# A change to a kernel

A Trainium2 kernel in raw Bass. Each change is traced through the code before it is run; then its result is given, and at the end why.

## The inputs

The reference program's inputs, by name, type and shape:

~~~text
x: float32 [6250, 256]
src: int32 [200000]
dst: int32 [200000]
L0_gnn_W_qkv: float32 [256, 768]
L0_gnn_W_o: float32 [256, 256]
L0_gnn_ln1_g: float32 [256]
L0_gnn_ln1_b: float32 [256]
L0_gnn_W_i: float32 [256, 1024]
L0_gnn_W_out2: float32 [1024, 256]
L0_gnn_ln2_g: float32 [256]
L0_gnn_ln2_b: float32 [256]
L0_ffn_sW1: float32 [256, 256]
L0_ffn_sb1: float32 [256]
L0_ffn_sW2: float32 [256, 128]
L0_ffn_sb2: float32 [128]
L0_ffn_sW3: float32 [128, 256]
L0_ffn_sb3: float32 [256]
L0_ffn_eW1: float32 [4, 256, 128]
L0_ffn_eb1: float32 [4, 128]
L0_ffn_eW2: float32 [4, 128, 64]
L0_ffn_eb2: float32 [4, 64]
L0_ffn_eW3: float32 [4, 64, 256]
L0_ffn_eb3: float32 [4, 256]
L0_ffn_gW: float32 [256, 4]
L0_ffn_gb: float32 [4]
~~~

## The kernel

This version passes the check below. Parts that the changes do not touch are left out, as marked.

~~~python
import concourse.bass as bass
from concourse import mybir
from contextlib import ExitStack
F32, BF16, I32 = mybir.dt.float32, mybir.dt.bfloat16, mybir.dt.int32
ALU, ACT, AX = mybir.AluOpType, mybir.ActivationFunctionType, mybir.AxisListType
class Shape:
    def __init__(s, nodes, edges, dim, heads):
        s.P = 128
        s.V, s.E, s.D, s.H = nodes, edges, dim, heads
        s.HD = dim // heads
        s.BLK = -(-nodes // s.P)
        s.TAIL = nodes - (s.BLK - 1) * s.P
        s.G = 8
        s.EC = -(-edges // s.P)
        s.EC = -(-s.EC // (4 * s.G)) * 4 * s.G
        s.GROUPS = s.EC // s.G
# ... lines 17 to 19 left out
        rows = -(-(edges + s.SL * nodes) // s.SL)
# ... lines 21 to 24 left out
        s.NT = 2
        s.TN = max(n for n in range(1, s.P + 1) if nodes % (s.NT * n) == 0)
# ... lines 27 to 29 left out
def build_prepare(nc, S, K, x, src, dst, w_qkv):
    P, D = S.P, S.D
    with ExitStack() as ctx:
        def sb(name, shape, dt):
            return ctx.enter_context(nc.sbuf_tensor(f"prep_{name}", shape, dt))
        def pb(name, shape, dt):
            return ctx.enter_context(nc.psum_tensor(f"prep_{name}", shape, dt))
        def sem(name):
            return K.stack.enter_context(nc.semaphore(f"prep_{name}"))
# ... lines 39 to 42 left out
        stats = sb("stats", [P, 2, 6], F32)
        mv = sb("mv", [P, 2, 2], F32)
        std = sb("std", [P, 2, 1], F32)
        rstd = sb("rstd", [P, 2, 1], F32)
        eps = sb("eps", [P, 1], F32)
# ... lines 48 to 55 stand in the diff
        kv_ps = pb("kv_ps", [P, 2 * D], F32)
        q_ps = pb("q_ps", [P, D], F32)
        deg_ps = pb("deg_ps", [P, S.BLK], F32)
        src_in, dst_in, w_in = sem("src_in"), sem("dst_in"), sem("w_in")
        x_in = [sem("x_in0"), sem("x_in1")]
        const, filled, tables = sem("const"), sem("filled"), sem("tables")
        lohi = sem("lohi")
# ... lines 63 to 73 stand in the diff
            step(1, 1, P, True)
            step(2, 0, P, False)
            step(3, 1, P, False)
            with engine.Fori(2, S.BLK // 2) as i:
                step(2 * i, 0, P, False)
                step(2 * i + 1, 1, P, False)
            step(S.BLK - 1, 0, S.TAIL, False)
        @block.sync
        def _(sp):
# ... lines 83 to 97 left out
            def step(t, b, n, first):
                if not first:
                    sp.wait_ge(hn, t - 1)
                    sp.sem_inc(turns_sp, 1)
                sp.dma_start(xt[0:n, b, :], x[bass.ds(t * P, n), :]).then_inc(x_in[b], 16)
# ... lines 103 to 106 left out
        def _(pool):
# ... lines 108 to 111 left out
            nc.gpsimd.iota(K.iota_i[:], pattern=[[1, P]], base=0, channel_multiplier=0).then_inc(const, 1)
            nc.gpsimd.memset(K.ident[:], 0.0).then_inc(const, 1)
            nc.gpsimd.memset(K.before[:], 1.0).then_inc(const, 1)
            nc.gpsimd.memset(K.is_node[:], 1.0).then_inc(const, 1)
            nc.gpsimd.memset(eps[:], 1e-5).then_inc(const, 1)
            pool.wait_ge(const, 5)
            nc.gpsimd.affine_select(out=K.ident[:], in_=K.ident[:], compare_op=ALU.not_equal, fill=1.0, base=0,
                                    pattern=[[-1, P]], channel_multiplier=1).then_inc(const, 1)
            nc.gpsimd.affine_select(out=K.before[:], in_=K.before[:], compare_op=ALU.is_gt, fill=0.0, base=0,
                                    pattern=[[1, P]], channel_multiplier=-1).then_inc(const, 1)
            nc.gpsimd.affine_select(out=K.is_node[:], in_=K.is_node[:], compare_op=ALU.is_gt, fill=0.0, base=S.V,
                                    pattern=[[-P, S.BLK]], channel_multiplier=-1).then_inc(const, 1)
            pool.wait_ge(const, 8)
            nc.gpsimd.tensor_copy(K.ident_b[:], K.ident[:]).then_inc(const, 1)
# ... lines 126 to 131 stand in the diff
            nc.vector.tensor_single_scalar(part_i[:], src_i[:], P - 1, ALU.bitwise_and).then_inc(lohi, 1)
            dve.wait_ge(lohi, 1)
            nc.vector.tensor_copy(K.lo[:, 0:S.EC], part_i[:]).then_inc(lohi, 1)
            dve.wait_ge(lohi, 2)
            nc.vector.tensor_single_scalar(part_i[:], src_i[:], 7, ALU.arith_shift_right).then_inc(lohi, 1)
            dve.wait_ge(lohi, 3)
            nc.vector.tensor_copy(K.hi[:, 0:S.EC], part_i[:]).then_inc(lohi, 1)
            nc.vector.tensor_scalar(K.pad[:], src_i[:], float(S.V), S.NOWHERE, ALU.is_ge, ALU.mult).then_inc(lohi, 1)
# ... lines 140 to 146 stand in the diff
                dve.wait_ge(bn, t + 1)
                dve.sem_inc(turns, 1)
# ... lines 149 to 164 stand in the diff
                        dve.wait_ge(rs, t + 1)
                        if not first:
                            dve.wait_ge(stored[b], (t - b) * 24)
                            dve.wait_ge(tr, t - 1)
                        nc.vector.tensor_scalar(ht[0:n, b, :], xt[0:n, b, :], mv[0:n, b, 0:1], rstd[0:n, b, :],
                                                ALU.subtract, ALU.mult).then_inc(hn, 1)
                    if j == 2 and not (first and b == 0):
                        take_kv(t - 1, 1 - b, P, first or (isinstance(t, int) and t == 2))
            def take_kv(t, b, n, first):
                dve.wait_ge(mm, t + 1)
                if not first:
                    dve.wait_ge(stored[b], (t - b) * 24)
                nc.vector.tensor_copy(qkv[0:n, b, D:3 * D], kv_ps[0:n, :]).then_inc(kvd, 1)
            tiles(dve, step)
            take_kv(S.BLK - 1, 0, S.TAIL, False)
            dve.wait_ge(counted, S.GROUPS)
# ... lines 181 to 187 stand in the diff
                    act.wait_ge(stored[b], (t - b) * 24)
                nc.scalar.activation(qkv[0:n, b, 0:D], q_ps[0:n, :], ACT.Copy,
                                     scale=float(S.HD) ** -0.5).then_inc(qd, 1)
                rows = bass.ds(t * P, n)
# ... lines 192 to 194 left out
            def store_kv(t, b, n):
                act.wait_ge(kvd, t + 1)
                act.dma_start(K.kv_dram[bass.ds(t * P, n), :], qkv[0:n, b, D:3 * D]).then_inc(stored[b], 16)
            def step(t, b, n, first):
                act.wait_ge(mvd, t + 1)
                nc.scalar.activation(std[0:n, b, :], mv[0:n, b, 1:2], ACT.Sqrt, bias=eps[0:n, :]).then_inc(sq, 1)
                one_before = not (first and b == 0)
                if one_before:
                    take_q(t - 1, 1 - b, P, first or (isinstance(t, int) and t == 2))
# ... lines 204 to 208 left out
            take_q(S.BLK - 1, 0, S.TAIL, False)
            store_kv(S.BLK - 1, 0, S.TAIL)
            act.wait_ge(stored[0], 48 * ((S.BLK + 1) // 2))
            act.wait_ge(stored[1], 48 * (S.BLK // 2))
# ... lines 213 to 228 stand in the diff
                    if j == 2:
                        pe.wait_ge(hn, t + 1)
                        if not (first and b == 0):
                            pe.wait_ge(hTd, t)
# ... lines 233 to 237 left out
                if not (first and b == 0):
# ... lines 239 to 248 left out
def build_rows(nc, S, K):
    P = S.P
    with ExitStack() as ctx:
        def sb(name, shape, dt):
            return ctx.enter_context(nc.sbuf_tensor(f"rows_{name}", shape, dt))
        def pb(name, shape, dt):
            return ctx.enter_context(nc.psum_tensor(f"rows_{name}", shape, dt))
        def sem(name):
            return K.stack.enter_context(nc.semaphore(f"rows_{name}"))
        di = sb("di", [P, S.BLK], I32)
        rows = sb("rows", [P, S.BLK], F32)
        ones = sb("ones", [P, S.RT], F32)
        total = sb("total", [P, S.BLK], F32)
        upto = sb("upto", [P, S.BLK], F32)
        base = sb("base", [P, 1], F32)
        start = sb("start", [P, S.BLK], F32)
        target = sb("target", [P, S.BLK], F32)
        target_i = sb("target_i", [P, S.BLK], I32)
# ... lines 267 to 270 left out
        total_ps = pb("total_ps", [P, S.BLK], F32)
        below_ps = pb("below_ps", [P, S.BLK], F32)
        base_ps = pb("base_ps", [P, 1], F32)
        d, pm, ld, st, sc = sem("d"), sem("pm"), sem("ld"), sem("st"), sem("sc")
        row_counts, targets, cums, flags, nodes = (sem(n) for n in ("row_counts", "targets", "cums", "flags", "nodes"))
        block = ctx.enter_context(nc.Block())
        @block.vector
        def _(dve):
            n = [0]
            def then(ins):
                n[0] += 1
                ins.then_inc(d, 1)
                dve.wait_ge(d, n[0])
            then(nc.vector.memset(ones[:], 1.0))
            then(nc.vector.tensor_single_scalar(di[:], K.degree[:], float(S.SL - 1), ALU.add))
            then(nc.vector.tensor_single_scalar(di[:], di[:], 3, ALU.arith_shift_right))
            then(nc.vector.tensor_single_scalar(rows[:], di[:], 1.0, ALU.max))
            then(nc.vector.tensor_tensor(rows[:], rows[:], K.is_node[:], ALU.mult))
            dve.sem_inc(row_counts, 1)
            dve.wait_ge(pm, 1)
            then(nc.vector.tensor_copy(total[:], total_ps[:]))
            then(nc.vector.tensor_tensor_scan(upto[:], ones[:, 0:S.BLK], total[:], 0.0, ALU.mult, ALU.add))
            then(nc.vector.tensor_tensor(start[:], upto[:], total[:], ALU.subtract))
            then(nc.vector.tensor_tensor(start[:], below_ps[:], start[:], ALU.add))
            then(nc.vector.tensor_single_scalar(K.pointer[:, 1, S.G, :], start[:], float(S.SL), ALU.mult))
            then(nc.vector.tensor_scalar(target[:], K.is_node[:], -S.NOWHERE, S.NOWHERE, ALU.mult, ALU.add))
            nc.vector.tensor_tensor(target_i[:], target[:], start[:], ALU.add).then_inc(targets, 1)
            dve.wait_ge(ld, 16)
            nc.vector.tensor_tensor_scan(cum[:], ones[:], mark[:], 0.0, ALU.mult, ALU.add).then_inc(cums, 1)
            nc.vector.tensor_single_scalar(flag[:], mark[:], S.NEG, ALU.mult).then_inc(flags, 1)
            dve.wait_ge(pm, 2)
            then(nc.vector.tensor_copy(base[:], base_ps[:]))
            nc.vector.tensor_scalar(node[:], cum[:], base[:], -1.0, ALU.add, ALU.add).then_inc(nodes, 1)
        @block.tensor
        def _(pe):
            pe.wait_ge(row_counts, 1)
            nc.tensor.matmul(total_ps[:], ones[:, 0:P], rows[:], start=True, stop=True)
# ... lines 308 to 311 left out
        def _(pool):
            pool.wait_ge(targets, 1)
            for c in range(S.BLK):
                pool.indirect_dma_start(
                    out=K.mark_table, out_offset=bass.IndirectOffsetOnAxis(ap=target_i[:, c:c + 1], axis=0),
                    in_=ones[:, 0:1], in_offset=None, bounds_check=S.ROWS - 1, oob_is_err=False).then_inc(sc, 16)
            pool.wait_ge(sc, 16 * S.BLK)
        @block.sync
        def _(sp):
            sp.wait_ge(sc, 16 * S.BLK)
# ... lines 322 to 326 left out
            sp.wait_ge(nodes, 1)
            sp.dma_start(K.node_table.rearrange("(p c) -> p c", p=P), node[:]).then_inc(st, 16)
            sp.wait_ge(st, 48)
def build_slots(nc, S, K):
    P, G, HALF = S.P, S.G, S.G // 2
    with ExitStack() as ctx:
        def sb(name, shape, dt):
            return ctx.enter_context(nc.sbuf_tensor(f"slots_{name}", shape, dt))
        def pb(name, shape, dt):
            return ctx.enter_context(nc.psum_tensor(f"slots_{name}", shape, dt))
        def sem(name):
            return K.stack.enter_context(nc.semaphore(f"slots_{name}"))
        hi1 = sb("hi1", [P, 2, G, S.BLK], BF16)
        lo1 = sb("lo1", [P, 2, G, P], BF16)
# ... lines 341 to 343 left out
        picked = sb("picked", [P, G, S.BLK], F32)
# ... lines 345 to 347 left out
        loT_ps = [pb(f"loT_ps{h}", [P, HALF, P], BF16) for h in range(2)]
        same_ps = [pb(f"same_ps{h}", [P, HALF, P], F32) for h in range(2)]
        run_ps = [pb(f"run_ps{h}", [P, HALF, S.BLK], F32) for h in range(2)]
# ... lines 351 to 372 left out
        def _(dve):
            def one_hots(g, b, first, col):
                if not first:
                    dve.wait_ge(looked, 2 * g - 2)
                nc.vector.tensor_tensor(
                    hi1[:, b], K.iota_b[:, 0:S.BLK].unsqueeze(1).to_broadcast([P, G, S.BLK]),
                    K.hi[:, col].unsqueeze(2).to_broadcast([P, G, S.BLK]), ALU.is_equal).then_inc(onehots, 1)
                nc.vector.tensor_tensor(
                    lo1[:, b], K.iota_b[:].unsqueeze(1).to_broadcast([P, G, P]),
                    K.lo[:, col].unsqueeze(2).to_broadcast([P, G, P]), ALU.is_equal).then_inc(onehots, 1)
            one_hots(0, 0, True, slice(0, G))
            def step(g, b, first):
                for h in range(2):
# ... lines 386 to 391 left out
                    nc.vector.tensor_tensor(K.pointer[:, b, 1 + h * HALF:1 + (h + 1) * HALF, :], run_ps[h][:],
                                            before.unsqueeze(1).to_broadcast([P, HALF, S.BLK]),
                                            ALU.add).then_inc(moved, 1)
                for h in range(2):
# ... lines 396 to 398 left out
                    nc.vector.tensor_tensor(same[:, h * HALF:(h + 1) * HALF, :], same_ps[h][:],
                                            K.before_b[:].unsqueeze(1).to_broadcast([P, HALF, P]),
                                            ALU.mult).then_inc(masked, 1)
                one_hots(g + 1, 1 - b, first and b == 0, bass.ds((g + 1) * G, G))
                for c in range(G):
# ... lines 404 to 406 left out
                    nc.vector.tensor_tensor_reduce(out=picked[:, c, :], in0=at_ps[c // HALF][:, c % HALF, :],
                                                   in1=hi1[:, b, c, :], scale=1.0, scalar=0.0, op0=ALU.mult,
                                                   op1=ALU.add, accum_out=slot_f[:, b, c:c + 1]).then_inc(picks, 1)
# ... lines 410 to 412 left out
                nc.vector.tensor_tensor(slot_i[:, b, :], slot_f[:, b, :], K.pad[:, bass.ds(g * G, G)],
                                        ALU.add).then_inc(slots, 1)
            groups(dve, step)
        @block.tensor
        def _(pe):
# ... lines 418 to 465 left out
        def _(act):
            def step(g, b, first):
                for h in range(2):
                    part = slice(h * HALF, (h + 1) * HALF)
# ... lines 470 to 472 left out
                    nc.scalar.activation(loT_b[:, part, :], loT_ps[h][:], ACT.Copy).then_inc(loT_ok, 1)
                    nc.scalar.activation(loT_f[:, part, :], loT_ps[h][:], ACT.Copy).then_inc(loT_ok, 1)
                if not first:
                    act.wait_ge(scattered[b], (g - b) * 8 * G)
                nc.scalar.activation(dst_s[:, b, :], K.dst_i[:, bass.ds(g * G, G)], ACT.Copy).then_inc(dsts, 1)
            groups(act, step)
        @block.gpsimd
        def _(pool):
# ... lines 481 to 490 left out
            pool.wait_ge(scattered[0], 8 * G * S.GROUPS)
            pool.wait_ge(scattered[1], 8 * G * S.GROUPS)
def build_attention(nc, S, K):
    P, D, H, SL, NB, MB, T = S.P, S.D, S.H, S.SL, S.NB, S.MB, S.RT
    GATHERS = 16 * (SL + 1)
    with ExitStack() as ctx:
        def sb(name, shape, dt):
            return ctx.enter_context(nc.sbuf_tensor(f"att_{name}", shape, dt))
        def pb(name, shape, dt):
            return ctx.enter_context(nc.psum_tensor(f"att_{name}", shape, dt))
        def sem(name):
            return K.stack.enter_context(nc.semaphore(f"att_{name}"))
# ... lines 503 to 574 left out
        def _(sp):
# ... lines 576 to 595 left out
        def _(pool):
# ... lines 597 to 623 left out
        def _(dve):
# ... lines 625 to 632 left out
            def weigh(i, u):
# ... lines 634 to 636 left out
                nc.vector.tensor_tensor(ev[u % 2][:].rearrange("p s (h c) -> p s h c", h=H),
                                        kv[b][:, :, D:2 * D].rearrange("p s (h c) -> p s h c", h=H),
                                        e[:, b].unsqueeze(3).to_broadcast([P, SL, H, S.HD]),
                                        ALU.mult).then_inc(weighted, 1)
# ... lines 641 to 645 left out
            def step(i, u):
# ... lines 647 to 651 left out
                nc.vector.tensor_tensor(prod[:], kv[b][:, :, 0:D], q[b][:].unsqueeze(1).to_broadcast([P, SL, D]),
                                        ALU.mult).then_inc(multiplied, 1)
# ... lines 654 to 665 left out
                nc.vector.tensor_tensor(score[:, b], raw[:], absent[:].unsqueeze(2).to_broadcast([P, SL, H]),
                                        ALU.add).then_inc(scored, 1)
# ... lines 668 to 684 left out
                nc.vector.tensor_tensor_scan(upto[:, b, :], flags[:, u, 0:P], maxT_ps[:], upto[:, pb_, P - 1:P],
                                             ALU.add, ALU.max).then_inc(scanned, 1)
                dve.wait_ge(scanned, 2 * t + 1)
                nc.vector.tensor_tensor_scan(top[:, b, ::-1], flags[:, u, P:0:-1], upto[:, b, ::-1], S.NEG,
                                             ALU.add, ALU.max).then_inc(scanned, 1)
# ... lines 690 to 701 left out
        def _(pe):
# ... lines 703 to 742 left out
        def _(act):
# ... lines 744 to 750 left out
            def place(i, u):
# ... lines 752 to 756 left out
                nc.scalar.activation(K.attT[:, :, bass.ds(n0 + 1, P - 1)], att_ps[u % 2][:, :, 1:P], ACT.Copy)
                nc.scalar.activation(K.denT[:, bass.ds(n0 + 1, P - 1)], den_ps[u % 2][:, 1:P], ACT.Copy).then_inc(placed, 1)
                act.wait_ge(columns, 2 * t + 2)
                for k in range(2):
                    nc.scalar.activation(K.attT[:, k, bass.ds(n0, 1)], K.attT[:, k, bass.ds(n0, 1)], ACT.Identity,
                                         bias=new_att[:, k:k + 1], scale=fadeT[:, b, k:k + 1]).then_inc(placed, 1)
                nc.scalar.activation(K.denT[:, bass.ds(n0, 1)], K.denT[:, bass.ds(n0, 1)], ACT.Identity,
                                     bias=new_den[:], scale=fade[:, b:b + 1]).then_inc(placed, 1)
# ... lines 765 to 779 left out
def build_dense(nc, S, K, A, out):
    P, D, H = S.P, S.D, S.H
    TN, NT = S.TN, S.NT
    N = TN * NT
    GR = S.V // N
    FF = A.w_i.shape[1]
    FC = FF // P
    NE, E1, E2 = A.e_w1.shape[0], A.e_w1.shape[2], A.e_w2.shape[2]
    M1, M2 = A.s_w1.shape[1], A.s_w2.shape[1]
    assert GR * N == S.V and GR % 2 == 1 and E1 == P and M2 == P and M1 == 2 * P and D == 2 * P
    with ExitStack() as ctx:
        def sb(name, shape, dt):
            return ctx.enter_context(nc.sbuf_tensor(f"mlp_{name}", shape, dt))
        def pb(name, shape, dt):
            return ctx.enter_context(nc.psum_tensor(f"mlp_{name}", shape, dt))
        def sem(name):
            return K.stack.enter_context(nc.semaphore(f"mlp_{name}"))
        w_o = sb("w_o", [P, 2, D], F32)
        w_i = sb("w_i", [P, 2, FF], F32)
# ... lines 799 to 801 left out
        s_w3 = sb("s_w3", [P, D], F32)
        e_w1 = sb("e_w1", [P, NE, 2, E1], F32)
        e_w2 = sb("e_w2", [P, NE, E2], F32)
        e_w3 = sb("e_w3", [E2 + 1, NE, D], F32)
        g_w = sb("g_w", [P, 2, NE], F32)
        s_b1 = sb("s_b1", [P, 2], F32)
        s_b2 = sb("s_b2", [P, 1], F32)
        s_b3 = sb("s_b3", [1, D], F32)
        e_b1 = sb("e_b1", [P, NE], F32)
        e_b2 = sb("e_b2", [E2, NE], F32)
        g_b = sb("g_b", [P, NE], F32)
        gains = sb("gains", [P, 4, D], F32)
        ones = sb("ones", [1, P], F32)
        minus_half = sb("minus_half", [P, NT], F32)
        earlier = sb("earlier", [P, NE, NE], F32)
        h = sb("h", [TN, 2, NT, D], F32)
        xr = sb("xr", [TN, 2, NT, D], F32)
        attn = sb("attn", [P, 2, N], F32)
# ... lines 820 to 825 left out
        preT = sb("preT", [P, 2, N], F32)
        inter = sb("inter", [P, FC, N], F32)
        z2 = sb("z2", [TN, NT, D], F32)
        x1 = sb("x1", [TN, 2, NT, D], F32)
        xn = sb("xn", [TN, 2, NT, D], F32)
        xnT = sb("xnT", [P, 2, N], F32)
        h1 = sb("h1", [P, 2, N], F32)
        h2 = sb("h2", [P, N], F32)
        a1 = sb("a1", [P, NE, N], F32)
        a2 = sb("a2", [E2 + 1, NE, N], F32)
        lg = sb("lg", [TN, NT, NE], F32)
        g1 = sb("g1", [TN, NT], F32)
        g2 = sb("g2", [TN, NT, NE], F32)
        g3 = sb("g3", [TN, NT, NE], F32)
        pg = sb("pg", [TN, NT, NE], F32)
        beats = sb("beats", [TN, NT, NE, NE], F32)
        ties = sb("ties", [TN, NT, NE, NE], F32)
        wt = sb("wt", [TN, NT, NE], F32)
        res = sb("res", [TN, 2, NT, D], F32)
        den_ps = pb("den_ps", [P, 2, N], F32)
# ... lines 846 to 852 stand in the diff
        in_x = [sem("in_x0"), sem("in_x1")]
        out_done = [sem("out_done0"), sem("out_done1")]
        turns, turns_pe, turns_pool = sem("turns"), sem("turns_pe"), sem("turns_pool")
        spread = sem("spread")
        normed = sem("normed")
        projected = sem("projected")
        zs = sem("zs")
# ... lines 860 to 866 left out
        acts = sem("acts")
        downs = sem("downs")
        x1s = sem("x1s")
        xns = sem("xns")
        logits = sem("logits")
# ... lines 872 to 878 stand in the diff
        EM = 1 + 1 + 2 + 2
        MM = FM + EM
        def groups(engine, step):
            step(0, 0, True, False)
            step(1, 1, True, True)
            step(2, 0, True, True)
            with engine.Fori(1, (GR - 3) // 2) as i:
                step(2 * i + 1, 1, True, True)
                step(2 * i + 2, 0, True, True)
            step(GR - 2, 1, True, True)
            step(GR - 1, 0, False, True)
            step(GR, 1, False, True)
        def is_int(g, n):
            return isinstance(g, int) and g == n
        def mm_base(g, second):
# ... lines 894 to 899 stand in the diff
                sp.dma_start(dst, src_).then_inc(weights, 16)
            load(w_o[:], A.w_o.rearrange("(k p) n -> p k n", p=P))
            load(w_i[:], A.w_i.rearrange("(k p) n -> p k n", p=P))
            load(w_2[:], A.w_out2.rearrange("(k p) n -> p k n", p=P))
            load(s_w1[:], A.s_w1.rearrange("(k p) n -> p k n", p=P))
            load(s_w2[:], A.s_w2.rearrange("(k p) n -> p k n", p=P))
            load(s_w3[:], A.s_w3)
            for e in range(NE):
                load(e_w1[:, e], A.e_w1[e].rearrange("(k p) n -> p k n", p=P))
                load(e_w2[:, e], A.e_w2[e])
                load(e_w3[0:E2, e], A.e_w3[e])
                load(e_b1[:, e:e + 1], A.e_b1[e].rearrange("(p o) -> p o", o=1))
                load(e_b2[:, e:e + 1], A.e_b2[e].rearrange("(p o) -> p o", o=1))
            load(e_w3[E2:E2 + 1], A.e_b3.rearrange("(o e) n -> o e n", o=1))
            load(g_w[:], A.g_w.rearrange("(k p) n -> p k n", p=P))
            for k in range(2):
                load(s_b1[:, k:k + 1], A.s_b1[k * P:(k + 1) * P].rearrange("(p o) -> p o", o=1))
            load(s_b2[:], A.s_b2.rearrange("(p o) -> p o", o=1))
            load(s_b3[:], A.s_b3.rearrange("(o n) -> o n", o=1))
            load(g_b[:], A.g_b.rearrange("(o n) -> o n", o=1).to_broadcast([P, NE]))
            for i, v in enumerate((A.ln1_g, A.ln1_b, A.ln2_g, A.ln2_b)):
                load(gains[:, i, :], v.rearrange("(o n) -> o n", o=1).to_broadcast([P, D]))
            def fetch(g, b, again):
                rows = bass.ds(g * N, N)
                if again:
                    sp.wait_ge(zs, g - 1)
# ... lines 926 to 929 left out
            def store(g, b):
                sp.wait_ge(results, NT * g + NT)
                sp.sem_inc(turns_pool, 1)
                sp.dma_start(out[bass.ds(g * N, N), :].rearrange("(j p) n -> p j n", p=TN), res[:, b])\
# ... lines 934 to 936 left out
            def step(g, b, more, back):
                if more and not is_int(g, GR - 2):
# ... lines 939 to 942 left out
            sp.wait_ge(out_done[0], 16 * ((GR + 1) // 2))
            sp.wait_ge(out_done[1], 16 * (GR // 2))
        WEIGHTS = 16 * (6 + 5 * NE + 7 + 4)
        @block.gpsimd
        def _(pool):
            nc.gpsimd.memset(ones[:], 1.0).then_inc(consts, 1)
# ... lines 949 to 951 left out
            nc.gpsimd.memset(a2[E2:E2 + 1], 1.0).then_inc(consts, 1)
            pool.wait_ge(consts, 4)
            nc.gpsimd.affine_select(out=earlier[:], in_=earlier[:], compare_op=ALU.is_gt, fill=0.0, base=0,
                                    pattern=[[1, NE], [-1, NE]], channel_multiplier=0).then_inc(consts, 1)
# ... lines 956 to 960 left out
            def step(g, b, more, back):
                if not is_int(g, GR):
                    power(3 * g + 2)
                    power(3 * g + 3)
                if more:
# ... lines 966 to 968 left out
        def _(dve):
# ... lines 970 to 974 left out
            class Chain:
                def __init__(self, start):
                    self.at = start
                def then(self, ins):
                    self.at = self.at + 1
                    ins.then_inc(step_v, 1)
                    dve.wait_ge(step_v, self.at)
            def normalise(c, v, o, count, eps, gain):
                for j in range(NT):
                    last = nc.vector.bn_stats(stats[:, j, :], v[:, j, :])
                c.then(last)
# ... lines 986 to 988 left out
                c.then(last)
                nc.vector.tensor_single_scalar(var[:], mv[:, :, 1], eps, ALU.add).then_inc(vars_, 1)
                dve.wait_ge(rstds, count)
                for j in range(NT):
                    last = nc.vector.tensor_scalar(o[:, j, :], v[:, j, :], mv[:, j, 0:1], rstd[:, j:j + 1],
                                                   ALU.subtract, ALU.mult)
                if gain is None:
                    return last
                c.then(last)
                gb = [gains[0:TN, gain + i, :].unsqueeze(1).to_broadcast([TN, NT, D]) for i in range(2)]
                c.then(nc.vector.tensor_tensor(o, o, gb[0], ALU.mult))
                return nc.vector.tensor_tensor(o, o, gb[1], ALU.add)
            def spread_out(g):
                dve.wait_ge(spread, g + 1)
                if not is_int(g, 0):
                    dve.wait_ge(projected, g)
                nc.vector.tensor_tensor(attn[:], K.attT[:, :, bass.ds(g * N, N)], den_ps[:], ALU.mult)\
                    .then_inc(normed, 1)
            def first_norm(g, b, c):
                dve.wait_ge(projected, g + 1)
                dve.wait_ge(in_h[b], (g - b) * 8 + 16)
                nc.vector.tensor_tensor(z[:], ya_ps[:], h[:, b], ALU.add).then_inc(zs, 1)
                dve.wait_ge(zs, g + 1)
                normalise(c, z[:], pre[:, b], 3 * g + 1, 1e-12, 0).then_inc(pres, 1)
            def second_norm(g, b, c):
                dve.wait_ge(downs, g + 1)
                dve.wait_ge(pres, g + 1)
                c.then(nc.vector.tensor_tensor(z2[:], yb_ps[:], pre[:, b], ALU.add))
                dve.wait_ge(in_x[b], (g - b) * 8 + 16)
                c.then(normalise(c, z2[:], z2[:], 3 * g + 2, 1e-12, 2))
                nc.vector.tensor_tensor(x1[:, b], z2[:], xr[:, b], ALU.add).then_inc(x1s, 1)
                dve.wait_ge(x1s, g + 1)
                if not (is_int(g, 0) or is_int(g, 1)):
                    dve.wait_ge(preTs, 2 * g - 2)
                normalise(c, x1[:, b], xn[:, b], 3 * g + 3, 1e-5, None).then_inc(xns, 1)
            wide = g1[:].unsqueeze(2).to_broadcast([TN, NT, NE])
            def gates(g, c):
                dve.wait_ge(logits, g + 1)
                c.then(nc.vector.tensor_tensor(lg[:], yb_ps[:, :, 0:NE],
                                               g_b[0:TN, :].unsqueeze(1).to_broadcast([TN, NT, NE]), ALU.add))
                c.then(nc.vector.tensor_reduce(g1[:], lg[:], AX.X, ALU.max))
                nc.vector.tensor_tensor(g2[:], lg[:], wide, ALU.subtract).then_inc(ex_in, 1)
                dve.wait_ge(ex_out, 2 * g + 1)
                c.then(nc.vector.tensor_reduce(g1[:], g3[:], AX.X, ALU.add))
                c.then(nc.vector.reciprocal(g1[:], g1[:]))
                c.then(nc.vector.tensor_tensor(pg[:], g3[:], wide, ALU.mult))
                c.then(nc.vector.tensor_reduce(g1[:], pg[:], AX.X, ALU.max))
                nc.vector.tensor_tensor(g2[:], pg[:], wide, ALU.subtract).then_inc(ex_in, 1)
                mine = pg[:].unsqueeze(3).to_broadcast([TN, NT, NE, NE])
                other = pg[:].unsqueeze(2).to_broadcast([TN, NT, NE, NE])
                c.then(nc.vector.tensor_tensor(beats[:], other, mine, ALU.is_gt))
                c.then(nc.vector.tensor_tensor(ties[:], other, mine, ALU.is_equal))
                c.then(nc.vector.tensor_tensor(ties[:], ties[:],
                                               earlier[0:TN].unsqueeze(1).to_broadcast([TN, NT, NE, NE]), ALU.mult))
                c.then(nc.vector.tensor_tensor(beats[:], beats[:], ties[:], ALU.add))
                c.then(nc.vector.tensor_reduce(wt[:], beats[:], AX.X, ALU.add))
                c.then(nc.vector.tensor_single_scalar(wt[:], wt[:], 2.0, ALU.is_lt))
            def gate_weights(g, c):
                dve.wait_ge(ex_out, 2 * g + 2)
                c.then(nc.vector.tensor_tensor(wt[:], wt[:], g3[:], ALU.mult))
                c.then(nc.vector.tensor_reduce(g1[:], wt[:], AX.X, ALU.add))
                c.then(nc.vector.reciprocal(g1[:], g1[:]))
                nc.vector.tensor_tensor(wt[:], wt[:], wide, ALU.mult).then_inc(lgs, 1)
            def finish(g, b, c):
                dve.wait_ge(lgs, g + 1)
                if not (is_int(g, 0) or is_int(g, 1)):
# ... lines 1055 to 1077 stand in the diff
                base = LA + g * (LA + LB) + (0 if is_int(g, 0) else (g - 1) * LC)
                if is_int(g, GR):
                    base = LA * GR + LB * GR + (GR - 1) * LC
                if more:
# ... lines 1082 to 1085 left out
                if not is_int(g, GR):
                    second_norm(g, b, c)
                if more:
# ... lines 1089 to 1092 left out
                want = base + (0 if is_int(g, GR) else LB) + (LA if more else 0) + (LC if back else 0)
# ... lines 1094 to 1097 left out
        def _(pe):
# ... lines 1099 to 1101 left out
            def spread_sums(g):
                if not is_int(g, 0):
                    pe.wait_ge(normed, g)
                for k in range(2):
                    last = nc.tensor.matmul(den_ps[:, k, :], K.spreader[:, k * P:(k + 1) * P],
                                            K.denT[:, bass.ds(g * N, N)], start=True, stop=True)
                last.then_inc(spread, 1)
            def project(g):
# ... lines 1110 to 1115 stand in the diff
                                                start=k == 0, stop=k == 1)
                last.then_inc(projected, 1)
            def turn(rows, count):
                pe.sem_inc(turns_pe, 1)
# ... lines 1120 to 1125 left out
            def mm_free(n, none=False):
                if not none:
                    pe.wait_ge(acts, n - 1)
            def gelu_layer(g, b):
# ... lines 1130 to 1141 stand in the diff
                    pe.wait_ge(x1s, g)
                    pe.wait_ge(ex_in, 2 * g - 1)
                pe.wait_ge(acts, at + FM)
                for j in range(NT):
                    for c in range(FC):
                        last = nc.tensor.matmul(yb_ps[:, j, :], inter[:, c, j * TN:(j + 1) * TN], w_2[:, c, :],
                                                start=c == 0, stop=c == FC - 1)
                last.then_inc(downs, 1)
            def gate_logits(g, b):
                pe.wait_ge(xns, g + 1)
                turn(xn[:, b], 2 * g + 2)
                pe.wait_ge(x1s, g + 1)
                for j in range(NT):
                    for k in range(2):
# ... lines 1156 to 1171 stand in the diff
                pair(3, [[(s_w2[:, k, :], h1[:, k, :]) for k in both]])
                pe.wait_ge(acts, at + 2)
                pair(4, [[(e_w2[:, e, :], a1[:, e, :])] for e in (0, 1)])
                pe.wait_ge(acts, at + 3)
                pair(5, [[(e_w2[:, e, :], a1[:, e, :])] for e in (2, 3)])
# ... lines 1177 to 1195 stand in the diff
                if more:
                    spread_sums(g + 1)
                if back:
                    gate_logits(g - 1, 1 - b)
                if not is_int(g, GR):
                    gelu_layer(g, b)
# ... lines 1202 to 1208 stand in the diff
            act.wait_ge(weights, WEIGHTS)
            act.wait_ge(consts, 5)
            def step(g, b, more, back):
                p = g - 1
# ... lines 1213 to 1215 left out
                if not is_int(g, GR):
# ... lines 1217 to 1220 left out
                    nc.scalar.activation(g3[:], g2[:], ACT.Exp).then_inc(ex_out, 1)
                if not is_int(g, GR):
                    at = mm_base(g, False)
                    for m in range(FM):
# ... lines 1225 to 1231 stand in the diff
                    act.wait_ge(ex_in, 2 * p + 2)
# ... lines 1233 to 1254 stand in the diff
class Kept:
    pass
def bass_gnn_ffn(nc, x, src, dst, w_qkv, w_o, ln1_g, ln1_b, w_i, w_out2, ln2_g, ln2_b, s_w1, s_b1, s_w2, s_b2,
                 s_w3, s_b3, e_w1, e_b1, e_w2, e_b2, e_w3, e_b3, g_w, g_b, out):
    S = Shape(x.shape[0], src.shape[0], x.shape[1], 8)
    K = Kept()
    A = Kept()
    A.x, A.w_o, A.ln1_g, A.ln1_b, A.w_i, A.w_out2, A.ln2_g, A.ln2_b = x, w_o, ln1_g, ln1_b, w_i, w_out2, ln2_g, ln2_b
    A.s_w1, A.s_b1, A.s_w2, A.s_b2, A.s_w3, A.s_b3 = s_w1, s_b1, s_w2, s_b2, s_w3, s_b3
    A.e_w1, A.e_b1, A.e_w2, A.e_b2, A.e_w3, A.e_b3, A.g_w, A.g_b = e_w1, e_b1, e_w2, e_b2, e_w3, e_b3, g_w, g_b
    K.h_dram = nc.dram_tensor("h_rows", [S.V, S.D], F32).ap()
    K.q_dram = nc.dram_tensor("q_rows", [S.V, S.D], F32).ap()
    K.kv_dram = nc.dram_tensor("kv_rows", [S.V, 2 * S.D], F32).ap()
    K.slot_table = nc.dram_tensor("slot_table", [S.SLOTS, 1], I32).ap()
    K.mark_table = nc.dram_tensor("mark_table", [S.ROWS, 1], F32).ap()
    K.flag_table = nc.dram_tensor("flag_table", [S.ROWS + 1], F32).ap()
    K.node_table = nc.dram_tensor("node_table", [S.ROWS], I32).ap()
    with ExitStack() as ctx:
        K.stack = ctx
        def sb(name, shape, dt, into=ctx):
            return into.enter_context(nc.sbuf_tensor(name, shape, dt))
        K.ident = sb("ident", [S.P, S.P], F32)
        K.ident_b = sb("ident_b", [S.P, S.P], BF16)
        K.before = sb("before", [S.P, S.P], F32)
        K.before_b = sb("before_b", [S.P, S.P], BF16)
        K.iota_i = sb("iota_i", [S.P, S.P], I32)
        K.iota_b = sb("iota_b", [S.P, S.P], BF16)
        K.iota_f = sb("iota_f", [S.P, S.P], F32)
        K.is_node = sb("is_node", [S.P, S.BLK], F32)
        with ExitStack() as edges:
            K.dst_i = sb("dst_i", [S.P, S.EC], I32, edges)
            K.hi = sb("hi", [S.P, S.EC + S.G], BF16, edges)
            K.lo = sb("lo", [S.P, S.EC + S.G], BF16, edges)
            K.pad = sb("pad", [S.P, S.EC], BF16, edges)
            K.degree = sb("degree", [S.P, S.BLK], F32, edges)
            K.pointer = sb("pointer", [S.P, 2, S.G + 1, S.BLK], F32, edges)
# ... lines 1291 to 1293 left out
        K.attT = sb("attT", [S.P, 2, S.V + S.P], F32)
        K.denT = sb("denT", [S.H, S.V + S.P], F32)
        K.spreader = sb("spreader", [S.H, S.D], F32)
# ... lines 1297 to 1302 left out
def kernel(**inputs):
# ... lines 1304 to 1309 left out
    for name in _INS:
        a = _np.ascontiguousarray(inputs[name])
        arrays[f"in_{name}_dram"] = a
        args.append(nc.dram_tensor(f"in_{name}_dram", a.shape, _mybir.dt.from_np(a.dtype), kind="ExternalInput").ap())
    x = inputs["x"]
    out = nc.dram_tensor("out_0_dram", x.shape, _mybir.dt.from_np(_np.dtype("float32")), kind="ExternalOutput").ap()
    bass_gnn_ffn(nc, *args, out)
    r = _run(nc, [arrays], core_ids=[0])
    return r.results[0]["out_0_dram"]
~~~

## The check

Each version is built for the chip and then run in the instruction-level simulator with its race detector on. The run must end, and the outputs must be finite and agree with the reference within bounds. A version can fail by a data race, a semaphore race, a deadlock, NaN or inf, wrong values, a read of memory that it has not written, or a refusal by the build. The simulator fills memory that was never written with NaN and refuses most reads of bytes that still belong to an earlier tile.

## Change 1, to the kernel above

~~~diff
--- before.py
+++ after.py
@@ -48,8 +48,10 @@
         ht = sb("ht", [P, 2, D], F32)
         hT = sb("hT", [P, 2, 2, P], F32)
         qkv = sb("qkv", [P, 2, 3 * D], F32)
-        hi1 = sb("hi1", [P, 2, S.G, S.BLK], BF16)
-        lo1 = sb("lo1", [P, 2, S.G, P], BF16)
+        GPT = S.GROUPS // S.BLK
+        hi1 = sb("hi1", [P, GPT, S.BLK, S.G], BF16)
+        lo1 = sb("lo1", [P, GPT, P, S.G], BF16)
+        iota_wide = sb("iota_wide", [P, P, S.G], BF16)
         empty_slots = sb("empty_slots", [P, S.SLOTS // P], I32)
         zero_marks = sb("zero_marks", [P, S.RT], F32)
         hT_ps = pb("hT_ps", [P, 2, P], F32)
@@ -63,11 +65,10 @@
         bn, mvd, sq, rs, hn = sem("bn"), sem("mvd"), sem("sq"), sem("rs"), sem("hn")
         tr, hTd, mm, kvd, qd = sem("tr"), sem("hTd"), sem("mm"), sem("kvd"), sem("qd")
         stored = [sem("stored0"), sem("stored1")]
-        lo_ok, hi_ok, counted = sem("lo_ok"), sem("hi_ok"), sem("counted")
+        ones_ok, counted = sem("ones_ok"), sem("counted")
         degrees = sem("degrees")
         turns, turns_sp = sem("turns"), sem("turns_sp")
         block = ctx.enter_context(nc.Block())
-        GPT = S.GROUPS // S.BLK
         assert GPT * S.BLK == S.GROUPS and GPT % 2 == 0 and S.BLK % 2 == 1
         def tiles(engine, step):
             step(0, 0, P, True)
@@ -126,6 +127,7 @@
             nc.gpsimd.tensor_copy(K.before_b[:], K.before[:]).then_inc(const, 1)
             nc.gpsimd.tensor_copy(K.iota_b[:], K.iota_i[:]).then_inc(const, 1)
             nc.gpsimd.tensor_copy(K.iota_f[:], K.iota_i[:]).then_inc(const, 1)
+            nc.gpsimd.tensor_copy(iota_wide[:], K.iota_i[:].unsqueeze(2).to_broadcast([P, P, S.G])).then_inc(const, 1)
         @block.vector
         def _(dve):
             dve.wait_ge(src_in, 48)
@@ -140,7 +142,7 @@
             nc.vector.memset(K.lo[:, S.EC:], 0).then_inc(lohi, 1)
             nc.vector.memset(K.hi[:, S.EC:], 0).then_inc(lohi, 1)
             dve.wait_ge(lohi, 7)
-            dve.wait_ge(const, 12)
+            dve.wait_ge(const, 13)
             def step(t, b, n, first):
                 dve.wait_ge(x_in[b], (t - b) * 8 + 16)
                 nc.vector.bn_stats(stats[0:n, b, :], xt[0:n, b, :]).then_inc(bn, 1)
@@ -149,16 +151,13 @@
                 nc.vector.bn_aggr(mv[0:n, b, :], stats[0:n, b, :]).then_inc(mvd, 1)
                 for j in range(GPT):
                     g = GPT * t + j
-                    if not (first and b == 0 and j < 2):
-                        dve.wait_ge(counted, g - 1)
-                    nc.vector.tensor_tensor(
-                        hi1[:, j % 2], K.iota_b[:, 0:S.BLK].unsqueeze(1).to_broadcast([P, S.G, S.BLK]),
-                        K.hi[:, bass.ds(g * S.G, S.G)].unsqueeze(2).to_broadcast([P, S.G, S.BLK]),
-                        ALU.is_equal).then_inc(hi_ok, 1)
-                    nc.vector.tensor_tensor(
-                        lo1[:, j % 2], K.iota_b[:].unsqueeze(1).to_broadcast([P, S.G, P]),
-                        K.lo[:, bass.ds(g * S.G, S.G)].unsqueeze(2).to_broadcast([P, S.G, P]),
-                        ALU.is_equal).then_inc(lo_ok, 1)
+                    if not (first and b == 0):
+                        dve.wait_ge(counted, g - GPT + 1)
+                    for one_hot, part, size in ((hi1, K.hi, S.BLK), (lo1, K.lo, P)):
+                        last = nc.vector.tensor_tensor(
+                            one_hot[:, j], iota_wide[:, 0:size, :],
+                            part[:, bass.ds(g * S.G, S.G)].unsqueeze(1).to_broadcast([P, size, S.G]), ALU.is_equal)
+                    last.then_inc(ones_ok, 1)
                     if j == 1:
                         dve.wait_ge(sq, t + 1)
                         nc.vector.reciprocal(rstd[0:n, b, :], std[0:n, b, :]).then_inc(rs, 1)
@@ -181,7 +180,7 @@
             nc.vector.tensor_copy(K.degree[:], deg_ps[:]).then_inc(degrees, 1)
         @block.scalar
         def _(act):
-            act.wait_ge(const, 12)
+            act.wait_ge(const, 13)
             def take_q(t, b, n, first):
                 act.wait_ge(mm, t + 1)
                 if not first:
@@ -213,16 +212,15 @@
         @block.tensor
         def _(pe):
             pe.wait_ge(w_in, 16)
-            pe.wait_ge(const, 12)
+            pe.wait_ge(const, 13)
             wv = w_sb[:].rearrange("p k (h c i) -> p k c h i", c=3, i=S.HD)
             def step(t, b, n, first):
                 for j in range(GPT):
                     g = GPT * t + j
-                    pe.wait_ge(lo_ok, g + 1)
-                    pe.wait_ge(hi_ok, g + 1)
+                    pe.wait_ge(ones_ok, g + 1)
                     last_group = not first and isinstance(t, int) and j == GPT - 1
                     for c in range(S.G):
-                        last = nc.tensor.matmul(deg_ps[:], lo1[:, j % 2, c, :], hi1[:, j % 2, c, :],
+                        last = nc.tensor.matmul(deg_ps[:], lo1[:, j, :, c], hi1[:, j, :, c],
                                                 start=(first and b == 0 and j == 0 and c == 0),
                                                 stop=(last_group and c == S.G - 1), skip_group_check=True)
                     last.then_inc(counted, 1)
@@ -846,7 +844,7 @@
         ya_ps = pb("ya_ps", [TN, NT, D], F32)
         yb_ps = pb("yb_ps", [TN, NT, D], F32)
         tr_ps = pb("tr_ps", [P, 2, N], F32)
-        mm_ps = [pb(f"mm_ps{i}", [P, 2, N], F32) for i in range(2)]
+        mm_ps = [pb(f"mm_ps{i}", [P, 2, D], F32) for i in range(2)]
         o_ps = [pb(f"o_ps{i}", [TN, 2, D], F32) for i in range(2)]
         weights, bias_in, consts, rden = sem("weights"), sem("bias_in"), sem("consts"), sem("rden")
         in_h = [sem("in_h0"), sem("in_h1")]
@@ -872,7 +870,6 @@
         lgs = sem("lgs")
         ex_in, ex_out = sem("ex_in"), sem("ex_out")
         outs = sem("outs")
-        used = sem("used")
         results = sem("results")
         block = ctx.enter_context(nc.Block())
         FM = FC // 2
@@ -894,6 +891,9 @@
             if second:
                 return (g + 2) * FM + g * EM if not is_int(g, GR - 1) else GR * FM + (GR - 1) * EM
             return g * FM + (g - 1) * EM if not is_int(g, 0) else 0
+        def out_banks(j):
+            one, two = (o_ps, mm_ps)[j]
+            return one[0:TN], two[0:TN], ya_ps[:, j, :]
         @block.sync
         def _(sp):
             def load(dst, src_):
@@ -1055,23 +1055,20 @@
                     dve.wait_ge(out_done[b], (g - b) * 8)
                 for j in range(NT):
                     r = res[:, b, j, :]
-                    for i in range(3):
-                        dve.wait_ge(outs, 3 * NT * g + 3 * j + i + 1)
-                        ps = o_ps[i % 2]
-                        if i == 0:
-                            c.then(nc.vector.tensor_tensor(r, ps[:, 0, :], x1[:, b, j, :], ALU.add))
-                        for k, e in ((1, 0),) if i == 0 else ((0, 1), (1, 2)) if i == 1 else ((0, 3),):
-                            last = nc.vector.scalar_tensor_tensor(
-                                out=r, in0=ps[:, k, :], scalar=wt[:, j, e:e + 1], in1=r,
-                                op0=ALU.mult, op1=ALU.add)
-                            if (i, k) == (1, 0):
-                                c.then(last)
-                        last.then_inc(used if i < 2 else results, 1)
-                        if i < 2:
-                            dve.wait_ge(used, 2 * NT * g + 2 * j + i + 1)
+                    one, two, three = out_banks(j)
+                    dve.wait_ge(outs, 2 * NT * g + 2 * j + 1)
+                    c.then(nc.vector.tensor_tensor(r, one[:, 0, :], x1[:, b, j, :], ALU.add))
+                    for o, e in ((one[:, 1, :], 0), (two[:, 0, :], 1), (two[:, 1, :], 2), (three, 3)):
+                        if e == 1:
+                            dve.wait_ge(outs, 2 * NT * g + 2 * j + 2)
+                        last = nc.vector.scalar_tensor_tensor(out=r, in0=o, scalar=wt[:, j, e:e + 1], in1=r,
+                                                              op0=ALU.mult, op1=ALU.add)
+                        if e < NE - 1:
+                            c.then(last)
+                    last.then_inc(results, 1)
             LA = 4
             LB = 1 + 5 + 2
-            LC = 15 + 2 * NT
+            LC = 15 + NE * NT
             spread_out(0)
             first_norm(0, 0, Chain(0))
             def step(g, b, more, back):
@@ -1110,6 +1107,8 @@
                 pe.wait_ge(normed, g + 1)
                 if not is_int(g, 0):
                     pe.wait_ge(zs, g)
+                if not (is_int(g, 0) or is_int(g, 1) or is_int(g, 2)):
+                    pe.wait_ge(results, NT * g - 2 * NT)
                 for j in range(NT):
                     for k in range(2):
                         last = nc.tensor.matmul(ya_ps[:, j, :], attn[:, k, j * TN:(j + 1) * TN], w_o[:, k, :],
@@ -1130,12 +1129,14 @@
                 pe.wait_ge(pres, g + 1)
                 turn(pre[:, b], 2 * g + 1)
                 at = mm_base(g, False)
+                if not (is_int(g, 0) or is_int(g, 1)):
+                    pe.wait_ge(results, NT * g - NT)
                 for m in range(FM):
                     mm_free(at + m, is_int(g, 0) and m < 2)
                     for i in range(2):
                         for k in range(2):
                             c = 2 * m + i
-                            last = nc.tensor.matmul(mm_ps[m % 2][:, i, :], w_i[:, k, c * P:(c + 1) * P],
+                            last = nc.tensor.matmul(mm_ps[m % 2][:, i, 0:N], w_i[:, k, c * P:(c + 1) * P],
                                                     preT[:, k, :], start=k == 0, stop=k == 1)
                     last.then_inc(mms, 1)
                 if not is_int(g, 0):
@@ -1156,16 +1157,18 @@
                         last = nc.tensor.matmul(yb_ps[:, j, 0:NE], xnT[:, k, j * TN:(j + 1) * TN], g_w[:, k, :],
                                                 start=k == 0, stop=k == 1)
                 last.then_inc(logits, 1)
-            def experts(g, b):
+            def experts(g, b, more):
                 at = mm_base(g, True)
                 def pair(m, parts):
                     mm_free(at + m)
                     for i, p in enumerate(parts):
                         for k, (w, v) in enumerate(p):
-                            last = nc.tensor.matmul(mm_ps[m % 2][0:w.shape[-1], i, :], w, v,
+                            last = nc.tensor.matmul(mm_ps[m % 2][0:w.shape[-1], i, 0:N], w, v,
                                                     start=k == 0, stop=k == len(p) - 1)
                     last.then_inc(mms, 1)
                 both = (0, 1)
+                if is_int(g, GR - 1):
+                    pe.wait_ge(results, NT * g)
                 pair(0, [[(s_w1[:, k, i * P:(i + 1) * P], xnT[:, k, :]) for k in both] for i in both])
                 pair(1, [[(e_w1[:, e, k, :], xnT[:, k, :]) for k in both] for e in (0, 1)])
                 pair(2, [[(e_w1[:, e, k, :], xnT[:, k, :]) for k in both] for e in (2, 3)])
@@ -1177,19 +1180,22 @@
                 pe.wait_ge(acts, at + 6)
                 if not is_int(g, 0):
                     pe.wait_ge(results, NT * g)
+                if more:
+                    pe.wait_ge(zs, g + 3)
+                elif is_int(g, GR - 2):
+                    pe.wait_ge(zs, GR)
+                for j in range(NT):
+                    nc.tensor.matmul(ya_ps[:, j, :], a2[:, NE - 1, j * TN:(j + 1) * TN], e_w3[:, NE - 1, :],
+                                     start=True, stop=True)
                 for j in range(NT):
                     nodes = slice(j * TN, (j + 1) * TN)
-                    def expert(o, e):
-                        return nc.tensor.matmul(o, a2[:, e, nodes], e_w3[:, e, :], start=True, stop=True)
-                    if j:
-                        pe.wait_ge(results, NT * g + j)
-                    nc.tensor.matmul(o_ps[0][:, 0, :], h2[:, nodes], s_w3[:], start=True, stop=False)
-                    nc.tensor.matmul(o_ps[0][:, 0, :], ones[:, 0:TN], s_b3[:], start=False, stop=True)
-                    expert(o_ps[0][:, 1, :], 0).then_inc(outs, 1)
-                    expert(o_ps[1][:, 0, :], 1)
-                    expert(o_ps[1][:, 1, :], 2).then_inc(outs, 1)
-                    pe.wait_ge(used, 2 * NT * g + 2 * j + 1)
-                    expert(o_ps[0][:, 0, :], 3).then_inc(outs, 1)
+                    one, two, _ = out_banks(j)
+                    nc.tensor.matmul(one[:, 0, :], h2[:, nodes], s_w3[:], start=True, stop=False)
+                    nc.tensor.matmul(one[:, 0, :], ones[:, 0:TN], s_b3[:], start=False, stop=True)
+                    for o, e in ((one[:, 1, :], 0), (two[:, 0, :], 1), (two[:, 1, :], 2)):
+                        last = nc.tensor.matmul(o, a2[:, e, nodes], e_w3[:, e, :], start=True, stop=True)
+                        if e != 1:
+                            last.then_inc(outs, 1)
             spread_sums(0)
             project(0)
             def step(g, b, more, back):
@@ -1202,7 +1208,7 @@
                 if more:
                     project(g + 1)
                 if back:
-                    experts(g - 1, 1 - b)
+                    experts(g - 1, 1 - b, more)
             groups(pe, step)
         @block.scalar
         def _(act):
@@ -1225,7 +1231,7 @@
                         act.wait_ge(mms, at + m + 1)
                         if m == 0 and not is_int(g, 0):
                             act.wait_ge(downs, g)
-                        nc.scalar.activation(inter[:, 2 * m:2 * m + 2, :], mm_ps[m % 2][:], ACT.Gelu)\
+                        nc.scalar.activation(inter[:, 2 * m:2 * m + 2, :], mm_ps[m % 2][:, :, 0:N], ACT.Gelu)\
                             .then_inc(acts, 1)
                 if back:
                     at = mm_base(p, True)
@@ -1233,22 +1239,22 @@
                     nc.scalar.activation(g3[:], g2[:], ACT.Exp).then_inc(ex_out, 1)
                     act.wait_ge(mms, at + 1)
                     for i in range(2):
-                        last = nc.scalar.activation(h1[:, i, :], mm_ps[0][:, i, :], ACT.Relu, bias=s_b1[:, i:i + 1])
+                        last = nc.scalar.activation(h1[:, i, :], mm_ps[0][:, i, 0:N], ACT.Relu, bias=s_b1[:, i:i + 1])
                     last.then_inc(acts, 1)
                     for m in (1, 2):
                         act.wait_ge(mms, at + m + 1)
                         for i in range(2):
                             e = 2 * (m - 1) + i
-                            last = nc.scalar.activation(a1[:, e, :], mm_ps[m % 2][:, i, :], ACT.Relu,
+                            last = nc.scalar.activation(a1[:, e, :], mm_ps[m % 2][:, i, 0:N], ACT.Relu,
                                                         bias=e_b1[:, e:e + 1])
                         last.then_inc(acts, 1)
                     act.wait_ge(mms, at + 4)
-                    nc.scalar.activation(h2[:], mm_ps[1][:, 0, :], ACT.Relu, bias=s_b2[:]).then_inc(acts, 1)
+                    nc.scalar.activation(h2[:], mm_ps[1][:, 0, 0:N], ACT.Relu, bias=s_b2[:]).then_inc(acts, 1)
                     for m in (4, 5):
                         act.wait_ge(mms, at + m + 1)
                         for i in range(2):
                             e = 2 * (m - 4) + i
-                            last = nc.scalar.activation(a2[0:E2, e, :], mm_ps[m % 2][0:E2, i, :], ACT.Relu,
+                            last = nc.scalar.activation(a2[0:E2, e, :], mm_ps[m % 2][0:E2, i, 0:N], ACT.Relu,
                                                         bias=e_b2[:, e:e + 1])
                         last.then_inc(acts, 1)
             groups(act, step)
~~~

### Trace

1. The hunks, in order.
 - Prepare buffers: `hi1`, `lo1` become GPT slots with the G axis innermost. `iota_wide` is new and `GPT` moves up.
 - Prepare semaphores: `lo_ok`, `hi_ok` merge into `ones_ok`.
 - Pool adds one `const` increment; the three waits go from 12 to 13.
 - DVE one-hot loop: slot `j`, wait `counted >= g - GPT + 1`.
 - PE degree matmuls: one wait, strided operands.
 - Dense PSUM: `mm_ps` becomes `[P, 2, D]`; `used` is removed; `out_banks` is added.
 - `finish`: two `outs` waits per j, and `LC = 15 + NE * NT`.
 - `project`, `gelu_layer`, `experts`: new waits on `results` and `zs`; expert outputs go to `o_ps`, `mm_ps`, `ya_ps`.
 - ACT: reads of `mm_ps` are cut to `0:N`.

2. Const count. Pool increments: iota and four memsets give 5, three `affine_select` give 8, `ident_b` 9, `before_b` 10, `iota_b` 11, `iota_f` 12, `iota_wide` 13. The copy reads `K.iota_i`, already covered by `wait_ge(const, 5)`. Its shape `[P, P, G]` matches, and integers up to 127 are exact in BF16. A value of 13 needs all increments.

3. One-hot slots. Is slot j rewritten while PE still reads it? At t=0 every slot is new and there is no wait. At t=1, g = GPT + j, so the wait is `counted >= j + 1`, the completion of group j, which was the slot's last reader. At t=5 the wait is 4·GPT + j + 1, again group g − GPT. The last tile follows the same formula. `K.hi` and `K.lo` are complete by `lohi` 7.

4. Only `lo1`'s instruction increments `ones_ok`. The Trainium skill's tensor page states that ScalarE and VectorE queues are strict FIFO, and the kernel's `bn_stats` pair relies on the same form. PE waits for g + 1, once per group, so the counts agree. PE takes `lo1[:, j, :, c]` as `[P, 128]` and `hi1[:, j, :, c]` as `[P, BLK]`, both with a step of 8 elements: legal, one step per dimension. The degree sum keeps its meaning.

5. Could the looser `counted` wait have protected something else? `ht` has its own waits on `stored` and `tr`, `qkv` on `stored`, `kv_ps` on `mm`, and `deg_ps` is read after `counted >= GROUPS`. The new wait points only to the previous tile's groups, so it adds no cycle. `iota_wide` costs 2 KiB and `lo1` costs 2 KiB per slot. No total is made.

6. PSUM in dense: den, ya, yb and tr take one bank each, `mm_ps` two and `o_ps` two, eight in all. Since D = 256, `mm_ps` is 2·256·4 = 2048 bytes, exactly a bank. N is at most 256, so `0:N` fits. Shapes into `inter`, `h1`, `a1`, `a2` remain N wide.

7. Counts in `outs`. For each j, PE increments after e=0 and after e=2: 2 per j and 4 per group. At g=0, DVE waits 1, 2, 3, 4; at g=5 it waits 21, 22, 23, 24. Expert 3's matmuls into `ya_ps` come earlier without an increment. The skill's tensor page says MATMULs complete in program order, so any of these increments covers them.

8. Chain count. `gates` has twelve `c.then` and `gate_weights` three: 15. In `finish` each j chains the add and e = 0, 1, 2, four in all, so with NE = 4 the total is 15 + 8 = 23, which equals the new `LC`. The e=3 instruction increments `results` once per j, so `store`'s `NT * g + NT` still holds. Each read-modify-write of `r` is fenced by the chain. Every instruction has just one PSUM tensor input.

9. Bank collisions inside `experts`. Both halves of `ya_ps` are written before the first `outs` increment, so PE is out of that bank when DVE may read it. Then `o_ps[0]`, `o_ps[1]`, `mm_ps[0]`, `mm_ps[1]` are each written before the increment that releases them. DVE may read `o_ps[0]` while PE writes `o_ps[1]`: different banks. ACT's last reads of `mm_ps` end at `acts >= at + 6`, waited before these writes.

10. Does the next user of `mm_ps` overtake DVE? `experts(g)` runs in PE step g+1, after `gelu_layer(g+1)`. The next writer is `gelu_layer(g+2)`, waiting for `results >= NT*(g+2) - NT` = 2(g+1), all of group g. For g=0 that is 2 at `gelu_layer(2)`. In the final step there is no gelu, and `experts(GR-1)` waits `results >= NT*(GR-1)` before pair 0. `o_ps` reuse is held by `results >= NT*g`.

11. `ya_ps` against the projection. Step g issues `project(g+1)` and then `experts(g-1)`. For experts(0) in step 1, project(2) is the last writer and `zs >= 3` means its DVE read is done. In a middle step, experts(4) waits 7, after project(6). In step GR−1 `more` is false and g = GR−2, so the wait is `zs >= GR`, the last projection. In step GR, the `results` wait covers the previous expert data. In reverse, `project(3)` overwrites experts(0)'s output and waits `results >= 6 - 4 = 2`, group 0 complete. `project(7)` waits 10, groups 0 to 4 complete, and experts(4) is indeed its predecessor.

12. Can `zs >= g + 3` form a cycle? DVE must run `first_norm(g+2)` before `finish(g)` in step g+1. That call's line is left out. The printed skeleton has `second_norm` then `if more:`, and `want` adds `LA` under `more` after `LB`; the initial base of `LA` comes from `first_norm(0, 0, Chain(0))`. This agrees with the norm standing before the tail. `first_norm` needs `projected >= g + 3`, issued by PE just before these experts. `gelu_layer(g)` waiting on `finish(g-2)` looks to an earlier step of both engines. No cycle shows.

13. Accumulation flags. Each start in a shared bank follows a closed group: `s_w3` then `ones` close before e=0 starts, and `project` finishes one j before the next. Clearing the written-bits of finished columns does not change their data, as the Trainium skill's PSUM page says. `a2` and `h2` are rewritten by ACT only after later `mms` increments, which follow these reads in PE order.

14. Balance. The riskiest new access is expert 3's write into `ya_ps`, shared with the projection. It is closed by `pe.wait_ge(zs, g + 3)` with its `GR - 2` twin, and in reverse by `pe.wait_ge(results, NT * g - 2 * NT)`. The residue is the unseen DVE order in step 12 and the space total not made in step 5. The forecast is a pass.

Verdict before the run: it passes the check (chance of passing: 86 in 100).

### Result

The version passed the check.

## Why change 1 passed

A near version failed with a data race:

~~~text
PsumBankConflict: PSUM bank conflict (core 0): DVE READ(mlp_ya_ps) and the earlier PE WRITE(mlp_ya_ps) both use PSUM bank 1, partitions 0-31, and nothing orders them: the earlier instruction is PE instruction #17491 and engine DVE is only synchronized with PE instructions through #17485.
Prior Instruction I-6220 :  PE Matmult out=[dt.float32@mlp_ya_ps_set+256:[[512, 125], [1, 256]]] in=[dt.float32@mlp_e_w3_set+768:[[1024, 65], [1, 256]], dt.float32@mlp_a2_set+875:[[1000, 65], [1, 125]]] start_tensor_calc=True stop_tensor_calc=True tile_size=(128, 128) tile_position=(0, 0)  update:S[mlp_outs]++1
[cut]
~~~

From that version to this one:

~~~diff
--- before.py
+++ after.py
@@ -1057,9 +1057,9 @@
                     r = res[:, b, j, :]
                     one, two, three = out_banks(j)
-                    dve.wait_ge(outs, 3 * NT * g + 3 * j + 1)
+                    dve.wait_ge(outs, 2 * NT * g + 2 * j + 1)
                     c.then(nc.vector.tensor_tensor(r, one[:, 0, :], x1[:, b, j, :], ALU.add))
                     for o, e in ((one[:, 1, :], 0), (two[:, 0, :], 1), (two[:, 1, :], 2), (three, 3)):
-                        if e:
-                            dve.wait_ge(outs, 3 * NT * g + 3 * j + max(e, 2))
+                        if e == 1:
+                            dve.wait_ge(outs, 2 * NT * g + 2 * j + 2)
                         last = nc.vector.scalar_tensor_tensor(out=r, in0=o, scalar=wt[:, j, e:e + 1], in1=r,
                                                               op0=ALU.mult, op1=ALU.add)
@@ -1186,9 +1186,12 @@
                     pe.wait_ge(zs, GR)
                 for j in range(NT):
+                    nc.tensor.matmul(ya_ps[:, j, :], a2[:, NE - 1, j * TN:(j + 1) * TN], e_w3[:, NE - 1, :],
+                                     start=True, stop=True)
+                for j in range(NT):
                     nodes = slice(j * TN, (j + 1) * TN)
-                    one, two, three = out_banks(j)
+                    one, two, _ = out_banks(j)
                     nc.tensor.matmul(one[:, 0, :], h2[:, nodes], s_w3[:], start=True, stop=False)
                     nc.tensor.matmul(one[:, 0, :], ones[:, 0:TN], s_b3[:], start=False, stop=True)
-                    for o, e in ((one[:, 1, :], 0), (two[:, 0, :], 1), (two[:, 1, :], 2), (three, 3)):
+                    for o, e in ((one[:, 1, :], 0), (two[:, 0, :], 1), (two[:, 1, :], 2)):
                         last = nc.tensor.matmul(o, a2[:, e, nodes], e_w3[:, e, :], start=True, stop=True)
                         if e != 1:
~~~

The easiest place to break is the bank of `ya_ps`, because both halves, `ya_ps[:, 0, :]` and `ya_ps[:, 1, :]`, share it. In the near version PE wrote expert 3 inside the j loop. DVE, released by the third `outs` increment of j=0, read half 0 while PE could still write half 1.

The message names that write: `mlp_ya_ps_set+256` is half 1, and `mlp_a2_set+875` is 3·250 + 125, expert 3 for j=1. DVE was synchronized only through #17485. If that is j=0's expert 3 matmul, the six matmuls of j=1 end at #17491, its own expert 3. That the DVE read is half 0 is likely, since the message gives no offset for it.

The passing version issues both `nc.tensor.matmul(ya_ps[:, j, :], ...)` before the first `outs` increment. Matmuls complete in program order, as the Trainium skill's TensorE page states, so either `outs` wait covers both. The counts drop to 2 per j, matching `2 * NT * g + 2 * j + 1` and `+ 2`. The deciding rule, from the message and the Trainium skill's PSUM page, is that ordering goes by bank and quadrant, not by address. The remaining writes of each j go to `o_ps` or `mm_ps`, so PE's j=1 writes miss the banks that DVE reads for j=0.

On a chip. No chip run of this version is shown, and a pass in the simulator leaves that open.

The trace in hindsight. The forecast was right. Step 9 decided it: "Both halves of `ya_ps` are written before the first `outs` increment", which is exactly what the near version lacked. Step 7 supplies the completion order, and its counts recompute: 1 to 4 at g=0 and 21 to 24 at g=5.

Recounted, `LC` is 12 + 3 + 8 = 23, `project(7)` waits for 14 − 4 = 10, and `experts(4)` waits for `zs` 7.

Step 12 rested on the left-out DVE lines for the place of `first_norm`, and step 5 formed no space total. The pass settles both for this build and simulator run: no deadlock and no refusal. Step 14 ranked the sharing with the projection as riskiest; the near failure lay between the two halves, which step 9 had closed.

To carry over. When a change puts several j outputs in one PSUM bank and quadrant, check that a semaphore wait ahead of the consumer's read covers the producer's writes to the whole bank, not only to the slice being read, or that the producer waits for that read before it writes there again.
